# A change to a kernel

A Trainium2 kernel in raw Bass. Each change is traced through the code before it is run; then its result is given, and at the end why.

## The inputs

The reference program's inputs, by name, type and shape:

~~~text
x: float32 [16, 256, 32, 32]
L0_conv_Wp: float32 [768, 256]
L0_conv_bp: float32 [768]
L0_conv_Wo: float32 [256, 256]
L0_conv_bo: float32 [256]
L1_conv_norm_w: float32 [256]
L1_conv_norm_b: float32 [256]
L1_conv_qkv_w: float32 [768, 256]
L1_conv_proj_w: float32 [256, 256]
L1_conv_proj_b: float32 [256]
~~~

## The kernel

This version passes the check below. Parts that the changes do not touch are left out, as marked.

~~~python
import numpy as np
import concourse.bass as bass
import concourse.mybir as mybir
from contextlib import ExitStack
F32 = mybir.dt.float32
F32R = mybir.dt.float32r
ALU = mybir.AluOpType
ACT = mybir.ActivationFunctionType
AX = mybir.AxisListType
P = 128
B, C, HW = 16, 256, 32 * 32
HEADS, D = 4, 64
CC = C // P
JT = HW // P
HALF = 512
IT = HALF // P
# ... lines 17 to 19 left out
Q_SCALE = D ** -0.5
L1_SCALE = C ** -0.5
LEAD = 6
LAG = 2
PRO, BODY, LAST = "prologue", "body", "last"
LOOPS = B - 1
def heads(*hs):
    return [("H", h, c) for h in hs for c in range(2)]
L1_UNITS = [("L", 0, 1), ("L", 0, 0)]
REST_UNITS = [("H", 2, 1)] + heads(3)
NEXT_TILES = [(REST_UNITS[i // IT], i % IT) for i in range(LEAD)]
def tiles_of(units, gen):
    return [(u, it, gen) for u in units for it in range(IT)]
SCHEDULE = {
    PRO: (9 + LEAD, None,
        {0: "w0", 1: "w1", 2: "w2", 3: "K0", 4: "Q0", 5: "w3", 6: "w4", 7: "w5", 8: "Va", 9: "Vb", 14: "Q1", 16: "K1"},
# ... lines 36 to 48 stand in the diff
    units = {PRO: first_units, BODY: REST_UNITS + first_units + L1_UNITS, LAST: REST_UNITS + L1_UNITS}[kind]
    lead_in, gap, fill, stat, do = SCHEDULE[kind]
    real = tiles_of(units, 0)
    order = [None] * lead_in + real
# ... lines 53 to 62 left out
SLOTS = {k: make_slots(k) for k in (PRO, BODY, LAST)}
# ... lines 64 to 68 left out
def finished(slots, s):
    return [slots[k]["tile"][0] for k in value_slots(slots, s) if slots[k]["tile"][1] == IT - 1]
def ring_order(kind):
    out = []
    for sl in SLOTS[kind]:
# ... lines 74 to 87 stand in the diff
    u, it, _ = slots[k]["tile"]
    return [(u, 2 * it), (u, 2 * it + 1)]
def order_of(pick):
    return {k: pick(k) for k in (PRO, BODY, LAST)}
def done_fills(kind, skip=()):
# ... lines 93 to 96 left out
NO_HI = ("W0", "W1")
ORDER = {
    "ring_full": order_of(ring_order),
    "t_full": order_of(lambda k: per_slot(k, lambda sl, s: jts(sl, s) if sl[s]["tile"] else [])),
# ... lines 101 to 111 stand in the diff
    "acc_done": order_of(lambda k: per_slot(k, finished)),
    "split_hi": order_of(lambda k: tasks(k, ("x0", "x1", "y0", "y1", "VS", "O0", "O1a", "O1b", "h0", "h1"))),
    "split_lo": order_of(lambda k: tasks(k, ("x0", "x1", "y0", "y1", "O0", "O1a", "O1b", "h0", "h1"))),
    "v3_lo": order_of(lambda k: tasks(k, ("VS",))),
# ... lines 116 to 122 left out
class At:
    def __init__(self, kind, n):
        self.kind, self.n = kind, n
    def base(self, name):
        o = ORDER[name]
        if self.kind == PRO:
            return 0
        if self.kind == BODY:
            return self.n * len(o[BODY]) + len(o[PRO])
        return LOOPS * len(o[BODY]) + len(o[PRO]) - len([k for k in o[BODY] if k in NEXT_X])
    def back(self, name, key):
        before = [BODY] if self.kind == LAST else [PRO, BODY]
        found = {len(ORDER[name][k]) - ORDER[name][k].index(key) - 1 for k in before}
        assert len(found) == 1, (name, key, found)
        return found.pop()
    def of(self, name, key, previous=False):
# ... lines 139 to 145 stand in the diff
        if tile in ORDER[name][self.kind]:
            return self.of(name, tile)
        return self.of(name, (tile[0], tile[1], 1), previous=True)
    def of_unit(self, name, u):
        if (u, 0) in ORDER[name][self.kind]:
            return self.of(name, (u, 0))
        return self.of(name, (u, 1), previous=True)
    def ring_buffer(self, key):
        first = 0 if self.kind == PRO else len(ORDER["ring_full"][PRO])
        return (first + ORDER["ring_full"][self.kind].index(key)) % 2
def build_program(nc, x, Wp, bp, Wo, bo, norm_w, norm_b, qkv_w, proj_w, proj_b, out):
    x_t = x.rearrange("b (cc p) h w -> b cc p (h w)", p=P)
    out_t = out.rearrange("b (cc p) h w -> b cc p (h w)", p=P)
    ctx = ExitStack()
    with ctx:
        def sb(name, shape, dt=F32):
# ... lines 162 to 167 stand in the diff
        chan_lo = sb("chan_lo", [P, CC, HW], F32R)
        q_st = sb("q_st", [P, HEADS, HW], F32R)
# ... lines 170 to 176 stand in the diff
        og_hi = sb("og_hi", [P, CC, HW], F32R)
        og_lo = sb("og_lo", [P, CC, HW], F32R)
        v1_hi = sb("v1_hi", [P, JT, C], F32R)
        v1_lo = sb("v1_lo", [P, JT, C], F32R)
# ... lines 181 to 183 left out
        wo_lo = sb("wo_lo", [P, CC, C], F32R)
        a_hi = sb("a_hi", [P, CC, C], F32R)
        a_lo = sb("a_lo", [P, CC, C], F32R)
        b_hi = sb("b_hi", [P, CC, C], F32R)
# ... lines 188 to 199 stand in the diff
        varp = sb("varp", [P, CC])
        mhalf = sb("mhalf", [P, CC])
        rstd = sb("rstd", [P, CC])
        ga = sb("ga", [P, CC])
# ... lines 204 to 209 stand in the diff
        pj_t = probs[:, 5, 0:2 * C].rearrange("p (a c) -> p a c", c=C)
        rows = nc.dram_tensor("rden_rows", [2, HALF], F32, kind="Internal").ap()
        ring = [ctx.enter_context(nc.psum_tensor(f"ring{i}", [P, HW], F32)) for i in range(2)]
        tbank = [ctx.enter_context(nc.psum_tensor(f"tbank{i}", [P, HALF], F32)) for i in range(2)]
# ... lines 214 to 228 stand in the diff
        stored = sem("stored")
        wp_loaded, w_loaded, vec_loaded, const_made, bias_scaled = sem("wp_loaded"), sem("w_loaded"), sem("vec_loaded"), sem("const_made"), sem("bias_scaled")
        K_COPIES, Q_COPIES = 6, 3
        CHAIN = 3
        block = ctx.enter_context(nc.Block())
        def buf(unit, it):
            return unit[2] * IT + it
        def row_of(kind, u):
            if u[2] == 1:
                return rden_row[:, :]
            if u in (("H", 3, 0), ("H", 0, 0)):
# ... lines 240 to 248 stand in the diff
            return x_stage[:, :] if pair == 1 else o_f[:, 0, :]
        def stage_tasks(sl, kind, n):
            return [d for d in sl["do"] if not (final_pass(kind, n) and d in NEXT_X)]
        def attention_part(name):
            half = "ab".find(name[2:]) if name[2:] else None
            return int(name[1]), slice(0, HW) if half is None else slice(half * HALF, (half + 1) * HALF)
        def image_passes(kind, n):
            return 0 if kind == PRO else n if kind == BODY else LOOPS
# ... lines 257 to 261 left out
        def projections(kind, n):
            return 1 if kind == PRO else n + 2
        def sp_part(sp, kind, n):
# ... lines 265 to 268 left out
            def copy(dst, src, done):
                sp.dma_start(dst, src).then_inc(done, 16)
# ... lines 271 to 310 left out
            def spread_row(u, gen=0, reuse=None):
                sp.wait_ge(rden_unit, at.of("rden_unit", (u, gen)))
                row, cols = rows[u[2]].rearrange("(t p) -> p t", p=P), u[2] * IT
                sp.dma_start(row[:, 0:2], rden[:, cols:cols + 2], allow_slow_non_contiguous=True).then_inc(row_sent, 16)
                if reuse:
                    sp.wait_ge(S[reuse[0]], at.of(*reuse))
                sp.dma_start(row[:, 2:4], rden[:, cols + 2:cols + 4], allow_slow_non_contiguous=True).then_inc(row_sent, 16)
                sp.wait_ge(row_sent, 32 * at.of("rden_unit", (u, gen)))
                part = row_rows(u)
                sp.dma_start(row_of(kind, u)[part, :], rows[u[2]:u[2] + 1].to_broadcast([part.stop - part.start, HALF])
                             ).then_inc(row_back[u[2]], 16)
# ... lines 322 to 329 left out
            H21, H30, H31, H00, H01, H10, H11, H20 = REST_UNITS + heads(0, 1) + [("H", 2, 0)]
            if kind == PRO:
# ... lines 332 to 340 left out
                sp.wait_ge(split_lo, at.of("split_lo", "y0"))
# ... lines 342 to 345 left out
            elif kind == BODY:
# ... lines 347 to 354 left out
                duplicate_k(1)
                spread_row(H10, reuse=("ring_full", (H11, IT - 1, 0)))
                if another:
                    sp.wait_ge(split_lo, at.of("split_lo", "h1"))
# ... lines 359 to 378 stand in the diff
        def pe_part(pe, kind, n):
            at = At(kind, n)
            slots = SLOTS[kind]
            ring_keys = ORDER["ring_full"][kind]
            def products(dst, terms, start=True, stop=True):
                for i, (lhs, rhs) in enumerate(terms):
                    last = nc.tensor.matmul(dst, lhs, rhs, start=start and i == 0,
                                            stop=stop and i == len(terms) - 1)
                return last
            def take_ring(key):
                i = ring_keys.index(key)
                if i >= 2:
                    old, previous = ring_keys[i - 2], False
                elif kind == PRO:
                    return ring[at.ring_buffer(key)]
                else:
# ... lines 395 to 402 stand in the diff
            def scores(tile):
                (layer, h, c), it, gen = tile
                dst = take_ring(tile)
                q = slice((c * IT + it) * P, (c * IT + it + 1) * P)
                if layer == "H":
                    if c == 0 and it == 0 and h % 2 == 0:
                        pe.wait_ge(lo_done, at.of("lo_done", f"K{h // 2}"))
                        pe.wait_ge(k_dup[h // 2], projections(kind, n) * K_COPIES * 16)
                        pe.wait_ge(q_moved[h // 2], projections(kind, n) * Q_COPIES * 16)
# ... lines 412 to 415 left out
                else:
                    if tile[0] == L1_UNITS[0] and it == 0:
                        pe.wait_ge(lo_done, at.of("lo_done", "g1"))
# ... lines 419 to 423 left out
                last.then_inc(ring_full, 1)
            def by_channel(dst, w_hi, w_lo, a_h, a_l):
                for j in range(2):
                    cols = slice(j * HALF, (j + 1) * HALF)
# ... lines 428 to 437 left out
                return last
            def filler(name):
                dst = take_ring(name)
# ... lines 441 to 458 stand in the diff
                            (raw_l1[:, a, m * P:(m + 1) * P], raw_l1[:, 2 + a, :]) for a in range(2)])
                elif name == "w5":
                    pe.wait_ge(lo_done, at.of("lo_done", "w3"))
# ... lines 462 to 464 left out
                elif name[0] in "QK":
                    t, pair = "QK".index(name[0]), int(name[1])
                    if kind == PRO:
                        pe.wait_ge(lo_done, at.of("lo_done", "w1"))
                        pe.wait_ge(split_hi, at.of("split_hi", "x1"))
                        pe.wait_ge(split_lo, at.of("split_lo", "x1"))
                    elif name == "K0":
                        pe.wait_ge(split_hi, at.base("split_hi"))
                        pe.wait_ge(split_lo, at.base("split_lo"))
                    cols = slice(pair * P, (pair + 1) * P)
# ... lines 475 to 479 left out
                elif name[0] == "W":
                    pe.wait_ge(split_hi, at.of("split_hi", "O1b"))
                    pe.wait_ge(split_lo, at.of("split_lo", "O1b"))
                    cols = slice(int(name[1]) * P, (int(name[1]) + 1) * P)
                    last = by_channel(dst, [wo_hi[:, cc, cols] for cc in range(CC)],
                                      [wo_lo[:, cc, cols] for cc in range(CC)], og_hi, og_lo)
                elif name[0] == "g":
                    pe.wait_ge(split_hi, at.of("split_hi", "h1"))
                    pe.wait_ge(split_lo, at.of("split_lo", "h1"))
                    cols = slice(int(name[1]) * P, (int(name[1]) + 1) * P)
# ... lines 490 to 494 left out
                last.then_inc(ring_full, 1)
            def stat(name):
                if name == "bo":
                    pe.wait_ge(vec_loaded, 10 * 16)
                    pe.wait_ge(lo_done, at.of("lo_done", "w2"))
                    for m in range(CC):
                        last = products(acc[1][:, m:m + 1], [
                            (w[:, cc, m * P:(m + 1) * P].bitcast(F32), bias0[:, 2, cc:cc + 1])
                            for cc in range(CC) for w in (wo_hi, wo_lo)])
                    last.then_inc(stat_full, 1)
# ... lines 505 to 529 stand in the diff
                for u, jt in jts(slots, s):
                    i = ORDER["t_full"][kind].index((u, jt))
                    first, final = jt == 0, jt == JT - 1
                    if first:
                        k = order.index(u)
                        if u[0] == "L":
                            pe.wait_ge(acc_done, at.base("acc_done") + k)
                        elif kind != PRO and k < 2:
                            pe.wait_ge(acc_done, at.base("acc_done"))
                        elif k >= 2:
# ... lines 540 to 547 stand in the diff
                            pe.wait_ge(v3_lo, at.base("v3_lo"))
                        if u == L1_UNITS[0]:
                            pe.wait_ge(lo_done, at.of("lo_done", "vb"))
                    pe.wait_ge(thi_done, at.base("t_full") + i + 1)
                    hi, lo = pt_hi[:, jt % 4, :], pt_lo[:, jt % 4, :]
                    if u[0] == "H":
                        v = v_st[:, u[1], jt, :]
                        nc.tensor.matmul(acc[u[2]][:, :], v, hi, start=first, stop=False)
                        pe.wait_ge(tlo_done, at.base("t_full") + i + 1)
                        last = nc.tensor.matmul(acc[u[2]][:, :], v, lo, start=False, stop=final)
                    else:
# ... lines 559 to 562 left out
                        pe.wait_ge(tlo_done, at.base("t_full") + i + 1)
# ... lines 564 to 584 left out
        def act_part(act, kind, n):
            at = At(kind, n)
            slots = SLOTS[kind]
            def upper(dst, src, **kw):
                return nc.scalar.activation(dst, src, ACT.Identity, **kw)
            def exponent(tile):
                u, it, _ = tile
# ... lines 592 to 598 stand in the diff
                act.wait_ge(ring_full, at.of("ring_full", name))
                if name in ("w0", "w1"):
                    cc = int(name[1])
# ... lines 602 to 611 left out
                elif name[0] in "QK":
                    t, pair = "QK".index(name[0]), int(name[1])
                    dst = (q_st, k_hh)[t]
                    if kind == PRO:
                        if name == "K0":
                            act.wait_ge(vec_loaded, 10 * 16)
                            nc.scalar.activation(bias0[:, 0, :], bias0[:, 0, :], ACT.Copy,
                                                 scale=Q_SCALE).then_inc(bias_scaled, 1)
# ... lines 620 to 648 left out
            def task(name):
                if name[0] in "xy":
# ... lines 651 to 655 left out
                    upper(chan_hi[:, cc, :], stage_of(name)).then_inc(split_hi, 1)
                elif name == "VS":
                    if kind == BODY:
                        act.wait_ge(pv_done, at.of("pv_done", (("H", 3, 1), JT - 1)))
                    act.wait_ge(hi_done, at.of("hi_done", "Vb"))
                    upper(v_st[:, HEADS - 1, :, 0:D],
                          x_stage[:, 0:JT * D].rearrange("p (j d) -> p j d", d=D)).then_inc(split_hi, 1)
                elif name[0] == "O":
                    if name == "O0":
                        act.wait_ge(o_scaled, at.of("o_scaled", ("H", 1, 1)))
                        if kind == BODY:
                            act.wait_ge(ring_full, at.of("ring_full", (L1_UNITS[1], IT - 1, 0)))
                    else:
                        act.wait_ge(o_scaled, at.of("o_scaled", ("H", 3, "ab".index(name[2]))))
                    pair, cols = attention_part(name)
                    upper(og_hi[:, pair, cols], o_f[:, pair, cols]).then_inc(split_hi, 1)
                elif name in ("s0", "s1"):
                    m = int(name[1])
                    act.wait_ge(stat_taken, at.of("stat_taken", "G1"))
                    if m == 1:
                        act.wait_ge(stats_done, at.of("stats_done", "s0"))
                    nc.scalar.activation(o_f[:, 1, :], resid[:, m, :], ACT.Square, bias=ngm[:, m:m + 1],
# ... lines 678 to 687 stand in the diff
                    return
                act.wait_ge(pv_done, at.of("pv_done", (u, JT - 1)))
                if h == 0 and c == 0:
                    act.wait_ge(q_moved[0], projections(kind, n) * Q_COPIES * 16)
                if h == 2 and c == 0 and kind == BODY:
# ... lines 693 to 698 stand in the diff
                for u in [] if last_slot else done:
                    take_lower(u)
                if sl["tile"]:
                    for u, jt in jts(slots, s):
                        i = ORDER["t_full"][kind].index((u, jt))
                        act.wait_ge(t_full, at.base("t_full") + i + 1)
                        if i >= 4 or kind != PRO:
                            act.wait_ge(pv_done, at.base("t_full") + i + 1 - 4)
# ... lines 707 to 719 stand in the diff
            def lower(dst, src, hi, scale=None, bias=None):
                if scale is None and bias is None:
                    return nc.vector.tensor_tensor(dst, src, hi.bitcast(F32), ALU.subtract)
# ... lines 723 to 725 left out
            def fill_lo(name):
                src = ring[at.ring_buffer(name)]
                if name in NO_HI:
                    dve.wait_ge(ring_full, at.of("ring_full", name))
# ... lines 730 to 740 left out
                elif name == "w4":
                    last = lower(a_lo[:, :, :], src[:, 0:2 * C].rearrange("p (t c) -> p t c", t=2), a_hi[:, :, :],
                                 scale=L1_SCALE)
# ... lines 744 to 760 left out
                elif name[0] == "V":
                    half = "ab".index(name[1])
                    jt = slice(half * JT // 2, (half + 1) * JT // 2)
# ... lines 764 to 766 left out
                elif name[0] == "W":
                    m = int(name[1])
                    dve.wait_ge(resid_loaded, (image_passes(kind, n) + 1) * CC * 16)
                    last = nc.vector.scalar_tensor_tensor(resid[:, m, :], src[:, :], vecs[:, 0, m:m + 1],
# ... lines 771 to 774 left out
                else:
                    half = "ab".index(name[1])
                    jt = slice(half * JT // 2, (half + 1) * JT // 2)
# ... lines 778 to 784 stand in the diff
                elif name == "G1":
                    nc.vector.tensor_scalar(ngm[:, :], src[:, 0:CC], -1.0, None, ALU.mult).then_inc(stat_taken, 1)
                else:
                    nc.vector.tensor_scalar(varp[:, :], src[:, 0:CC], EPS, None, ALU.add).then_inc(stat_taken, 1)
            def task(name):
                if name == "VS":
# ... lines 791 to 831 stand in the diff
                for u in done if urgent else []:
                    take_result(u)
                if sl["stat"]:
                    take_stat(sl["stat"])
                if sl["tile"]:
                    for u, jt in jts(slots, s):
# ... lines 838 to 862 stand in the diff
                                   pattern=[[-GSIZE, P // GSIZE], [0, GSIZE]], channel_multiplier=1).then_inc(const_made, 1)
                pool.wait_ge(const_made, 4)
# ... lines 865 to 923 stand in the diff
            if gen == 1:
                units = [t[0] for t in (sl["tile"] for sl in SLOTS[at.kind]) if t and t[1] == 0]
                old = units[REST_UNITS.index(u) - 2]
                act.wait_ge(t_full, at.of("t_full", (old, JT - 1)))
# ... lines 928 to 930 left out
            if k >= 0:
                act.wait_ge(t_full, at.of("t_full", (units[k], JT - 1)))
            elif at.kind != PRO:
# ... lines 934 to 942 stand in the diff
            whole(sp, sp_part)
        @block.gpsimd
        def _(pool):
# ... lines 946 to 976 left out
~~~

## The check

Each version is built for the chip and then run in the instruction-level simulator with its race detector on. The run must end, and the outputs must be finite and agree with the reference within bounds. A version can fail by a data race, a semaphore race, a deadlock, NaN or inf, wrong values, a read of memory that it has not written, or a refusal by the build. The simulator fills memory that was never written with NaN and refuses most reads of bytes that still belong to an earlier tile. The race detector takes semaphore waits and drains, with what follows from them, as order. Queue order serves between TensorE's matmuls and transposes, except in the row-tile case below; on another engine it does not order a compute instruction's write after an earlier compute instruction's read, whatever the distance. It also counts as data races, when nothing orders them, two engines on one PSUM bank and 32-partition quadrant, reads included; two matmuls from different row tiles of one tiling mode into one bank and quadrant; and two Pool instructions in which different Q7 cores both read or both write the same 16 partitions, the cores being counted from each operand's start partition. A wait on an engine's compute instruction covers its earlier compute instructions. Most reads of SBUF or PSUM bytes last written under another tensor's name are refused, padding included.

## Change 1, to the kernel above

~~~diff
--- before.py
+++ after.py
@@ -36,13 +36,13 @@
         {10: "bo"},
         {0: ["x0", "x1"], 13: ["VS"], 20: ["y0"], 24: ["y1"], 33: ["O0"]}),
     BODY: (0, None,
-        {0: "K0", 1: "Q0", 7: "Va", 9: "Vb", 15: "W0", 16: "W1", 18: "Q1", 19: "K1", 22: "g0", 23: "g1", 26: "va", 30: "vb"},
-        {17: "G1", 19: "G2"},
-        {10: ["O1a"], 14: ["O1b"], 15: ["VS"], 17: ["s0"], 18: ["s1"], 19: ["m0", "h0"], 20: ["m1", "h1"], 34: ["y0"], 37: ["y1"], 38: ["O0"]}),
+        {0: "K0", 1: "Q0", 7: "Va", 9: "Vb", 16: "W0", 17: "W1", 18: "Q1", 19: "K1", 23: "g0", 24: "g1", 26: "va", 30: "vb"},
+        {18: "G1", 20: "G2"},
+        {11: ["O1a"], 14: ["VS"], 15: ["O1b"], 18: ["s0"], 19: ["s1"], 20: ["m0", "h0"], 21: ["m1", "h1"], 34: ["y0"], 37: ["y1"], 38: ["O0"]}),
     LAST: (0, (12, 14),
-        {14: "W0", 15: "W1", 18: "g0", 19: "g1", 20: "va", 22: "vb"},
-        {16: "G1", 17: "G2"},
-        {10: ["O1a"], 13: ["O1b"], 16: ["s0", "s1"], 17: ["m0", "m1", "h0", "h1"]}),
+        {15: "W0", 16: "W1", 19: "g0", 20: "g1", 21: "va", 23: "vb"},
+        {17: "G1", 18: "G2"},
+        {11: ["O1a"], 14: ["O1b"], 17: ["s0", "s1"], 18: ["m0", "m1", "h0", "h1"]}),
 }
 def make_slots(kind):
     first_units = heads(0, 1) + [("H", 2, 0)]
@@ -74,14 +74,23 @@
         out += [sl["fill"]] if sl["fill"] else []
         out += [sl["score"]] if sl["score"] else []
     return out
-def softmax_tile(kind, s):
+def softmax_tiles(kind, s):
     if s == 0:
-        return None if kind == PRO else (*NEXT_TILES[-1], 0)
-    return SLOTS[kind][s - 1]["score"]
+        return []
+    last = [SLOTS[kind][s]["score"]] if s == len(SLOTS[kind]) - 1 else []
+    return [t for t in [SLOTS[kind][s - 1]["score"]] + last if t]
+def norm_tiles(kind, s, late):
+    if late:
+        return [t for t in softmax_tiles(kind, s) if t[0][0] == "L" and t[1] == IT - 1]
+    return [t for t in softmax_tiles(kind, s - 1) if t[0][0] == "L" and t[1] != IT - 1] if s else []
+def rden_units(kind, s=None):
+    if s is None:
+        return [r for k in range(len(SLOTS[kind])) for r in rden_units(kind, k)]
+    return [(t[0], t[2]) for t in softmax_tiles(kind, s) if t[0][0] == "H" and t[1] == IT - 1]
 def softmax_order(kind):
-    return [t for t in (softmax_tile(kind, s) for s in range(len(SLOTS[kind]))) if t]
-def rden_units(kind):
-    return [(t[0], t[2]) for t in softmax_order(kind) if t[1] == IT - 1]
+    return [t for s in range(len(SLOTS[kind])) for t in softmax_tiles(kind, s)]
+def norm_order(kind):
+    return [t for s in range(len(SLOTS[kind])) for late in (False, True) for t in norm_tiles(kind, s, late)]
 def per_slot(kind, of):
     return [x for s in range(len(SLOTS[kind])) for x in of(SLOTS[kind], s)]
 def jts(slots, k):
@@ -101,11 +110,12 @@
     "pv_done": order_of(lambda k: per_slot(k, lambda sl, s: [j for v in value_slots(sl, s) for j in jts(sl, v)])),
     "max_done": order_of(softmax_order),
     "exp_done": order_of(softmax_order),
+    "rden_done": order_of(norm_order),
+    "norm_done": order_of(norm_order),
     "rden_unit": order_of(lambda k: rden_units(k)),
     "row_back0": order_of(lambda k: [r for r in rden_units(k) if r[0][2] == 0]),
     "row_back1": order_of(lambda k: [r for r in rden_units(k) if r[0][2] == 1]),
     "o_scaled": order_of(lambda k: [u for u in per_slot(k, finished) if u[0] == "H"]),
-    "part_done": order_of(lambda k: [(u, m) for u in per_slot(k, finished) if u[0] == "L" for m in range(CC)]),
     "hi_done": order_of(lambda k: done_fills(k, NO_HI)),
     "lo_done": order_of(done_fills),
     "acc_lower": order_of(lambda k: [u for u in per_slot(k, finished) if u[0] == "H"]),
@@ -139,7 +149,7 @@
         if previous:
             return self.base(name) - self.back(name, key)
         order = ORDER[name][self.kind]
-        if self.kind == BODY and isinstance(self.n, int):
+        if self.kind == BODY and isinstance(self.n, int) and self.n == LOOPS - 1:
             order = [k for k in order if k not in NEXT_X]
         return self.base(name) + order.index(key) + 1
     def of_tile(self, name, tile):
@@ -162,6 +172,9 @@
             return ctx.enter_context(nc.sbuf_tensor(name, shape, dt))
         def sem(name):
             return ctx.enter_context(nc.semaphore(name))
+        probs_at = (nc.sbuf_base + 31) // 32 * 32
+        probs = sb("probs", [P, 2 * IT, HW])
+        probs_word = nc.alloc_sbuf_tensor_at("probs_word", [P, 2 * IT, HW], F32R, offset=probs_at)
         x_stage = sb("x_stage", [P, HW])
         resid = sb("resid", [P, CC, HW])
         chan_hi = sb("chan_hi", [P, CC, HW], F32R)
@@ -170,7 +183,6 @@
         k_hh = sb("k_hh", [P, HEADS, HW], F32R)
         k_ll = sb("k_ll", [P, HEADS, HW], F32R)
         v_st = sb("v_st", [P, HEADS, JT, 2 * D], F32R)
-        probs = sb("probs", [P, 2 * IT, HW])
         pt_hi = sb("pt_hi", [P, 4, HALF], F32R)
         pt_lo = sb("pt_lo", [P, 4, HALF], F32R)
         o_f = sb("o_f", [P, CC, HW])
@@ -188,12 +200,13 @@
         b_lo = sb("b_lo", [P, CC, C], F32R)
         bias0 = sb("bias0", [P, 3, CC])
         vecs = sb("vecs", [P, 4, CC])
-        ident = sb("ident", [P, P])
         gmean = sb("gmean", [P, P])
+        ident_word = sb("ident_word", [P, P], F32R)
         negmax = sb("negmax", [P, 2 * IT])
         den = sb("den", [P, 2 * IT])
         rden = sb("rden", [P, 2 * IT])
         rden_row = sb("rden_row", [P, HALF])
+        ident = rden_row[:, 0:P]
         csum = sb("csum", [P, CC])
         ngm = sb("ngm", [P, CC])
         spread = sb("spread", [P, CC])
@@ -204,6 +217,9 @@
         gam = sb("gam", [P, CC])
         gb = sb("gb", [P, CC])
         raw_wp = probs[:, 0:2, :].rearrange("p a (b c) -> p (a b) c", c=C)
+        word_wp = probs_word[:, 0:2, :].rearrange("p a (b c) -> p (a b) c", c=C)
+        word_wo = probs_word[:, 2, 0:2 * C].rearrange("p (a c) -> p a c", c=C)
+        word_pj = probs_word[:, 2, 2 * C:4 * C].rearrange("p (a c) -> p a c", c=C)
         raw_wo = probs[:, 2, 0:2 * C].rearrange("p (a c) -> p a c", c=C)
         raw_pj = probs[:, 2, 2 * C:4 * C].rearrange("p (a c) -> p a c", c=C)
         raw_l1 = probs[:, 3:5, :].rearrange("p a (b c) -> p (a b) c", c=C)
@@ -214,15 +230,15 @@
         acc = [ctx.enter_context(nc.psum_tensor(f"acc{i}", [P, HALF], F32)) for i in range(2)]
         S = {name: sem(name) for name in ORDER}
         ring_full, t_full, pv_done = S["ring_full"], S["t_full"], S["pv_done"]
-        max_done, exp_done, rden_unit = S["max_done"], S["exp_done"], S["rden_unit"]
+        max_done, exp_done, rden_done = S["max_done"], S["exp_done"], S["rden_done"]
+        norm_done, rden_unit, o_scaled = S["norm_done"], S["rden_unit"], S["o_scaled"]
         row_back, row_sent = (S["row_back0"], S["row_back1"]), sem("row_sent")
-        o_scaled, part_done = S["o_scaled"], S["part_done"]
         hi_done, lo_done, acc_lower, acc_done = S["hi_done"], S["lo_done"], S["acc_lower"], S["acc_done"]
         split_hi, split_lo, v3_lo, h_done = S["split_hi"], S["split_lo"], S["v3_lo"], S["h_done"]
         stat_full, stat_taken = S["stat_full"], S["stat_taken"]
         stats_done, affine_done = S["stats_done"], S["affine_done"]
         thi_done, tlo_done = sem("thi_done"), sem("tlo_done")
-        chain = sem("chain")
+        chain, ident_made = sem("chain"), sem("ident_made")
         x_loaded, resid_loaded = sem("x_loaded"), sem("resid_loaded")
         k_dup = [sem("k_dup0"), sem("k_dup1")]
         q_moved = [sem("q_moved0"), sem("q_moved1")]
@@ -240,9 +256,9 @@
                 return resid[:, 0, 0:HALF] if kind == PRO else x_stage[:, HALF:HW]
             return q_st[:, 1, 0:HALF].bitcast(F32)
         def row_rows(u):
-            return slice(0, P) if u[0] == "L" else slice(D * (u[1] % 2), D * (u[1] % 2) + D)
+            return slice(D * (u[1] % 2), D * (u[1] % 2) + D)
         def final_pass(kind, n):
-            return kind == BODY and isinstance(n, int)
+            return kind == BODY and isinstance(n, int) and n == LOOPS - 1
         def stage_of(name):
             return o_f[:, 1, :] if name in ("x1", "h0") else x_stage[:, :]
         def lower_q(pair):
@@ -359,20 +375,16 @@
                     load_x(image, 0)
                 spread_row(H11, reuse=("o_scaled", H01))
                 spread_row(H20, reuse=("o_scaled", H10))
-                spread_row(L1_UNITS[0], reuse=("o_scaled", H11))
                 if another:
                     sp.wait_ge(split_lo, at.of("split_lo", "y0"))
                     load_x(image, 1)
-                spread_row(L1_UNITS[1], reuse=("o_scaled", H20))
                 store(L1_UNITS[0])
-                spread_row(H21, 1)
+                spread_row(H21, 1, reuse=("o_scaled", H11))
                 store(L1_UNITS[1])
             else:
                 spread_row(H30)
                 load_residual(B - 1)
                 spread_row(H31, reuse=("o_scaled", H21))
-                spread_row(L1_UNITS[0], reuse=("o_scaled", H31))
-                spread_row(L1_UNITS[1])
                 store(L1_UNITS[0])
                 store(L1_UNITS[1])
                 sp.wait_ge(stored, (B * 4 + 1) * 16)
@@ -395,8 +407,6 @@
                     old, previous = ORDER["ring_full"][BODY][i - 2], True
                 if isinstance(old, str):
                     pe.wait_ge(lo_done, at.of("lo_done", old))
-                elif previous and old[:2] == NEXT_TILES[-1]:
-                    pe.wait_ge(exp_done, at.of("exp_done", (*old[:2], 0)))
                 else:
                     pe.wait_ge(exp_done, at.of("exp_done", old, previous))
                 return ring[at.ring_buffer(key)]
@@ -441,18 +451,19 @@
                 if name in ("w0", "w1"):
                     if name == "w0":
                         pe.wait_ge(wp_loaded, 6 * 16)
+                        pe.wait_ge(ident_made, 1)
                         pe.wait_ge(const_made, 5)
                     cc = int(name[1])
                     for t in range(6):
-                        last = nc.tensor.transpose(dst[:, t * P:(t + 1) * P], raw_wp[:, t, cc * P:(cc + 1) * P], ident[:, :])
+                        last = nc.tensor.transpose(dst[:, t * P:(t + 1) * P].bitcast(F32R), word_wp[:, t, cc * P:(cc + 1) * P], ident_word[:, :])
                 elif name in ("w2", "w3"):
                     if name == "w2":
                         pe.wait_ge(w_loaded, 3 * 16)
-                    raw = raw_wo if name == "w2" else raw_pj
+                    raw = word_wo if name == "w2" else word_pj
                     for cc in range(CC):
                         for a in range(2):
-                            last = nc.tensor.transpose(dst[:, cc * C + a * P:cc * C + (a + 1) * P],
-                                                       raw[:, a, cc * P:(cc + 1) * P], ident[:, :])
+                            last = nc.tensor.transpose(dst[:, cc * C + a * P:cc * C + (a + 1) * P].bitcast(F32R),
+                                                       raw[:, a, cc * P:(cc + 1) * P], ident_word[:, :])
                 elif name == "w4":
                     for m in range(CC):
                         last = products(dst[:, m * C:(m + 1) * C], [
@@ -505,25 +516,26 @@
                     return
                 if name == "G1":
                     pe.wait_ge(lo_done, at.of("lo_done", "W1"))
-                    pe.wait_ge(acc_done, at.of("acc_done", ("H", 3, 1)))
+                    pe.wait_ge(acc_done, at.of("acc_done", ("H", 0, 0) if kind == BODY else ("H", 3, 0)))
                     moving = csum[:, :]
                 else:
-                    if kind == BODY:
-                        pe.wait_ge(acc_done, at.of("acc_done", ("H", 0, 0)))
                     pe.wait_ge(stats_done, at.of("stats_done", "s1"))
                     moving = spread[:, :]
-                products(acc[1 if name == "G1" else 0][:, 0:CC], [(gmean[:, :], moving)]).then_inc(stat_full, 1)
+                products(acc[0][:, 0:CC], [(gmean[:, :], moving)]).then_inc(stat_full, 1)
             def transposes(s):
                 u, it, _ = slots[s]["tile"]
                 if it == 0:
-                    pe.wait_ge(exp_done, at.of_tile("exp_done", (u, IT - 1, 0)))
+                    if u[0] == "L":
+                        pe.wait_ge(norm_done, at.of("norm_done", (u, IT - 1, 0)))
+                    else:
+                        pe.wait_ge(exp_done, at.of_tile("exp_done", (u, IT - 1, 0)))
                 for u, jt in jts(slots, s):
                     i = ORDER["t_full"][kind].index((u, jt))
                     if i >= 2 or kind != PRO:
                         pe.wait_ge(tlo_done, at.base("t_full") + i - 1)
                     for q in range(IT):
-                        last = nc.tensor.transpose(tbank[jt % 2][:, q * P:(q + 1) * P],
-                                                   probs[:, buf(u, q), jt * P:(jt + 1) * P], ident[:, :])
+                        last = nc.tensor.transpose(tbank[jt % 2][:, q * P:(q + 1) * P].bitcast(F32R),
+                                                   probs_word[:, buf(u, q), jt * P:(jt + 1) * P], ident_word[:, :])
                     last.then_inc(t_full, 1)
             def values(s):
                 order = ORDER["acc_done"][kind]
@@ -540,8 +552,8 @@
                             pe.wait_ge(acc_done, at.base("acc_done") + k - 1)
                         if u == ("H", 0, 0):
                             pe.wait_ge(lo_done, at.of("lo_done", "Vb"))
-                        if u == ("H", 0, 1):
-                            pe.wait_ge(stat_taken, at.of("stat_taken", "G1" if kind == BODY else "bo"))
+                        if u == ("H", 0, 1) and kind == PRO:
+                            pe.wait_ge(stat_taken, at.of("stat_taken", "bo"))
                         if u == ("H", 1, 0) and kind == BODY or u == L1_UNITS[0] and kind == LAST:
                             pe.wait_ge(stat_taken, at.of("stat_taken", "G2"))
                         if u == ("H", 3, 0):
@@ -592,7 +604,7 @@
                 act.wait_ge(max_done, at.of("max_done", tile))
                 free_probs(act, at, tile)
                 b = buf(u, it)
-                nc.scalar.activation(probs[:, b, :], ring[ring_of(at, tile)][:, :], ACT.Exp, bias=negmax[:, b:b + 1],
+                nc.scalar.activation(probs[:, b, :], ring[at.ring_buffer(tile)][:, :], ACT.Exp, bias=negmax[:, b:b + 1],
                                      accum_out=den[:, b:b + 1]).then_inc(exp_done, 1)
             def fill_hi(name):
                 src = ring[at.ring_buffer(name)]
@@ -678,10 +690,12 @@
                                          accum_out=spread[:, m:m + 1]).then_inc(stats_done, 1)
                 elif name in ("h0", "h1"):
                     cc = int(name[1])
-                    act.wait_ge(h_done, at.of("h_done", f"m{cc}"))
-                    if kind == BODY and cc == 0:
-                        act.wait_ge(ring_full, at.of("ring_full", "K1"))
-                    upper(chan_hi[:, cc, :], stage_of(name)).then_inc(split_hi, 1)
+                    if cc == 0:
+                        act.wait_ge(affine_done, at.of("affine_done", "affine"))
+                        if kind == BODY:
+                            act.wait_ge(ring_full, at.of("ring_full", "K1"))
+                    upper(chan_hi[:, cc, :], resid[:, cc, :], bias=gb[:, cc:cc + 1],
+                          scale=ga[:, cc:cc + 1]).then_inc(split_hi, 1)
             def take_lower(u):
                 layer, h, c = u
                 if layer == "L":
@@ -693,6 +707,9 @@
                     act.wait_ge(split_lo, at.of("split_lo", "h1"))
                 nc.scalar.activation(o_f[D * (h % 2):D * (h % 2) + D, h // 2, c * HALF:(c + 1) * HALF],
                                      acc[c][D:2 * D, :], ACT.Identity).then_inc(acc_lower, 1)
+            if kind == PRO:
+                act.wait_ge(const_made, 3)
+                upper(ident_word[:, :], ident).then_inc(ident_made, 1)
             for s, sl in enumerate(slots):
                 done = finished(slots, s)
                 last_slot = s == len(slots) - 1
@@ -707,13 +724,14 @@
                         upper(pt_hi[:, jt % 4, :], tbank[jt % 2][:, :]).then_inc(thi_done, 1)
                 for u in done if last_slot else []:
                     take_lower(u)
-                tile = softmax_tile(kind, s)
-                if tile:
+                for tile in softmax_tiles(kind, s)[:1]:
                     exponent(tile)
                 if sl["fill"] and sl["fill"] not in NO_HI:
                     fill_hi(sl["fill"])
                 for name in stage_tasks(sl, kind, n):
                     task(name)
+                for tile in softmax_tiles(kind, s)[1:]:
+                    exponent(tile)
         def dve_part(dve, kind, n):
             at = At(kind, n)
             slots = SLOTS[kind]
@@ -778,7 +796,7 @@
                     last = lower(v1_lo[:, jt, :], src[:, :].rearrange("p (j c) -> p j c", c=C), v1_hi[:, jt, :])
                 last.then_inc(lo_done, 1)
             def take_stat(name):
-                src = acc[0 if name == "G2" else 1]
+                src = acc[1 if name == "bo" else 0]
                 dve.wait_ge(stat_full, at.of("stat_full", name))
                 if name == "bo":
                     nc.vector.tensor_tensor(vecs[:, 0, :], src[:, 0:CC], vecs[:, 0, :], ALU.add).then_inc(stat_taken, 1)
@@ -791,41 +809,38 @@
                     dve.wait_ge(split_hi, at.of("split_hi", "VS"))
                     stage = x_stage[:, 0:JT * D].rearrange("p (j d) -> p j d", d=D)
                     lower(v_st[:, HEADS - 1, :, D:2 * D], stage, v_st[:, HEADS - 1, :, 0:D]).then_inc(v3_lo, 1)
-                elif name in ("m0", "m1"):
-                    cc = int(name[1])
-                    if cc == 1:
-                        if kind == BODY:
-                            dve.wait_ge(q_moved[1], projections(kind, n) * Q_COPIES * 16)
-                    else:
-                        dve.wait_ge(affine_done, at.of("affine_done", "affine"))
-                    nc.vector.tensor_scalar(stage_of(f"h{cc}"), resid[:, cc, :], ga[:, cc:cc + 1], gb[:, cc:cc + 1],
-                                            ALU.mult, ALU.add).then_inc(h_done, 1)
             def take_result(u):
                 layer, h, c = u
                 cols = slice(c * HALF, (c + 1) * HALF)
                 if layer == "H":
-                    dve.wait_ge(row_back[c], 16 * at.of_unit(f"row_back{c}", u))
                     dve.wait_ge(acc_lower, at.of("acc_lower", u))
                     rows = slice(D * (h % 2), D * (h % 2) + D)
                     o = o_f[rows, h // 2, cols]
                     nc.vector.tensor_tensor(o, acc[c][0:D, :], o, ALU.add).then_inc(acc_done, 1)
                 else:
-                    dve.wait_ge(row_back[c], 16 * at.of_unit(f"row_back{c}", u))
                     dve.wait_ge(pv_done, at.of("pv_done", (u, JT - 1)))
                     for m in range(CC):
-                        nc.vector.tensor_tensor(acc[m][:, :], acc[m][:, :], row_of(kind, u), ALU.mult).then_inc(part_done, 1)
-                    for m in range(CC):
-                        dve.wait_ge(part_done, at.of("part_done", (u, m)))
                         last = nc.vector.scalar_tensor_tensor(resid[:, m, cols], acc[m][:, :], vecs[:, 3, m:m + 1],
                                                               resid[:, m, cols], ALU.add, ALU.add)
                     last.then_inc(acc_done, 1)
+            def maximum(tile):
+                b = buf(*tile[:2])
+                dve.wait_ge(ring_full, at.of("ring_full", tile))
+                nc.vector.tensor_reduce(negmax[:, b:b + 1], ring[at.ring_buffer(tile)][:, :], axis=AX.X, op=ALU.max,
+                                        negate=True).then_inc(max_done, 1)
+            def reciprocal(tile):
+                b = buf(*tile[:2])
+                dve.wait_ge(exp_done, at.of("exp_done", tile))
+                if tile[1] == 0:
+                    name = f"row_back{tile[0][2]}"
+                    rows_before = [r for r in ORDER[name][kind] if r[1] == 0]
+                    dve.wait_ge(S[name], 16 * at.of(name, rows_before[-1]))
+                nc.vector.reciprocal(rden[:, b:b + 1], den[:, b:b + 1]).then_inc(rden_done, 1)
             for s, sl in enumerate(slots):
-                tile = softmax_tile(kind, s)
-                if tile:
-                    b = buf(*tile[:2])
-                    dve.wait_ge(ring_full, ring_value(at, tile))
-                    nc.vector.tensor_reduce(negmax[:, b:b + 1], ring[ring_of(at, tile)][:, :], axis=AX.X, op=ALU.max,
-                                            negate=True).then_inc(max_done, 1)
+                for tile in softmax_tiles(kind, s)[:1]:
+                    maximum(tile)
+                for tile in norm_tiles(kind, s, False):
+                    reciprocal(tile)
                 done = finished(slots, s)
                 urgent = s + 1 < len(slots) and any(
                     slots[v]["tile"][0][0] == "L" for v in value_slots(slots, s + 1)) or ("H", 3, 1) in done
@@ -838,25 +853,30 @@
                         i = ORDER["t_full"][kind].index((u, jt))
                         dve.wait_ge(thi_done, at.base("t_full") + i + 1)
                         lower(pt_lo[:, jt % 4, :], tbank[jt % 2][:, :], pt_hi[:, jt % 4, :]).then_inc(tlo_done, 1)
+                for tile in softmax_tiles(kind, s)[1:]:
+                    maximum(tile)
                 for u in [] if urgent else done:
                     take_result(u)
                 if sl["fill"]:
                     fill_lo(sl["fill"])
                 for name in stage_tasks(sl, kind, n):
                     task(name)
-                tile = softmax_tile(kind, s)
-                if tile and tile[1] == IT - 1:
-                    cols = slice(buf(tile[0], 0), buf(tile[0], 0) + IT)
-                    dve.wait_ge(exp_done, at.of("exp_done", tile))
+                for tile in norm_tiles(kind, s, True):
+                    reciprocal(tile)
+                for u, gen in rden_units(kind, s):
+                    cols = slice(buf(u, 0), buf(u, 0) + IT)
+                    dve.wait_ge(exp_done, at.of("exp_done", (u, IT - 1, gen)))
+                    if kind != PRO or u not in (("H", 0, 0), ("H", 0, 1)):
+                        dve.wait_ge(row_back[u[2]], 16 * (at.of(f"row_back{u[2]}", (u, gen)) - 1))
                     nc.vector.reciprocal(rden[:, cols], den[:, cols]).then_inc(rden_unit, 1)
         def pool_part(pool, kind, n):
             at = At(kind, n)
             slots = SLOTS[kind]
             if kind == PRO:
-                pool.memset(ident[:, :], 0.0).then_inc(const_made, 1)
+                pool.memset(ident, 0.0).then_inc(const_made, 1)
                 pool.memset(gmean[:, :], 1.0 / (GSIZE * HW)).then_inc(const_made, 1)
                 pool.wait_ge(const_made, 2)
-                pool.affine_select(out=ident[:, :], in_=ident[:, :], compare_op=ALU.not_equal, fill=1.0, base=0,
+                pool.affine_select(out=ident, in_=ident, compare_op=ALU.not_equal, fill=1.0, base=0,
                                    pattern=[[-1, P]], channel_multiplier=1).then_inc(const_made, 1)
                 g = gmean[:, :].rearrange("p (g c) -> p g c", c=GSIZE)
                 pool.affine_select(out=g, in_=g, compare_op=ALU.is_ge, fill=0.0, base=0,
@@ -865,59 +885,70 @@
                 pool.affine_select(out=g, in_=g, compare_op=ALU.is_ge, fill=0.0, base=GSIZE - 1,
                                    pattern=[[GSIZE, P // GSIZE], [0, GSIZE]], channel_multiplier=-1).then_inc(const_made, 1)
             behind = (split_lo, at.base("split_lo")) if kind != PRO else None
-            halves = False
+            halves = kind != PRO and {BODY: False, LAST: False}[kind]
+            def full_width():
+                nonlocal halves
+                if halves:
+                    pool.wait_ge(*behind)
+                halves = False
             for s, sl in enumerate(slots):
+                for tile in norm_tiles(kind, s, False) + norm_tiles(kind, s, True):
+                    full_width()
+                    b = buf(*tile[:2])
+                    pool.wait_ge(rden_done, at.of("rden_done", tile))
+                    pool.tensor_tensor(probs[:, b, :], probs[:, b, :], rden[:, b:b + 1].to_broadcast([P, HW]), ALU.mult).then_inc(norm_done, 1)
+                    behind = (norm_done, at.of("norm_done", tile))
+                if sl["stat"] == "G2":
+                    steps = [(rstd, varp, mhalf, ALU.pow), (ga, rstd, vecs[:, 1, :], ALU.mult),
+                             (gam, ngm, ga, ALU.mult), (gb, vecs[:, 2, :], gam, ALU.add)]
+                    full_width()
+                    pool.wait_ge(stat_taken, at.of("stat_taken", "G2"))
+                    for i, (dst, a, b, op) in enumerate(steps):
+                        if i:
+                            pool.wait_ge(chain, image_passes(kind, n) * CHAIN + i)
+                        pool.tensor_tensor(dst[:, :], a[:, :], b[:, :], op).then_inc(
+                            chain if i < CHAIN else affine_done, 1)
+                    behind = (affine_done, at.of("affine_done", "affine"))
+                for name in stage_tasks(sl, kind, n):
+                    if name in ("m0", "m1"):
+                        cc = int(name[1])
+                        full_width()
+                        if cc == 0:
+                            pool.wait_ge(affine_done, at.of("affine_done", "affine"))
+                        elif kind == BODY:
+                            pool.wait_ge(q_moved[1], projections(kind, n) * Q_COPIES * 16)
+                        pool.tensor_scalar(stage_of(f"h{cc}"), resid[:, cc, :], ga[:, cc:cc + 1], gb[:, cc:cc + 1],
+                                           ALU.mult, ALU.add).then_inc(h_done, 1)
+                        behind = (h_done, at.of("h_done", name))
+                    elif name[0] in "xyOh":
+                        if name[0] == "O":
+                            cc, cols = attention_part(name)
+                            hi, lo, src = og_hi, og_lo, o_f[:, cc, cols]
+                        else:
+                            cc, cols = int(name[1]), slice(0, HW)
+                            hi, lo, src = chan_hi, chan_lo, stage_of(name)
+                        full_width()
+                        pool.wait_ge(split_hi, at.of("split_hi", name))
+                        if name[0] == "h":
+                            pool.wait_ge(h_done, at.of("h_done", f"m{cc}"))
+                        pool.tensor_tensor(lo[:, cc, cols], src, hi[:, cc, cols].bitcast(F32),
+                                           ALU.subtract).then_inc(split_lo, 1)
+                        behind = (split_lo, at.of("split_lo", name))
                 for u in finished(slots, s):
                     if u[0] == "H":
                         part = row_rows(u)
                         o = o_f[part, u[1] // 2, u[2] * HALF:(u[2] + 1) * HALF]
                         if behind:
                             pool.wait_ge(*behind)
-                        if kind != PRO and s < 6:
-                            pool.wait_ge(o_scaled, at.base("o_scaled"))
+                        pool.wait_ge(row_back[u[2]], 16 * at.of_unit(f"row_back{u[2]}", u))
                         pool.wait_ge(acc_done, at.of("acc_done", u))
                         pool.tensor_tensor(o, o, row_of(kind, u)[part, :], ALU.mult).then_inc(o_scaled, 1)
                         behind, halves = (o_scaled, at.of("o_scaled", u)), True
-                if sl["stat"] == "G2":
-                    steps = [(rstd, varp, mhalf, ALU.pow), (ga, rstd, vecs[:, 1, :], ALU.mult),
-                             (gam, ngm, ga, ALU.mult), (gb, vecs[:, 2, :], gam, ALU.add)]
-                    if halves:
-                        pool.wait_ge(*behind)
-                    pool.wait_ge(stat_taken, at.of("stat_taken", "G2"))
-                    behind, halves = (affine_done, at.of("affine_done", "affine")), False
-                    for i, (dst, a, b, op) in enumerate(steps):
-                        if i:
-                            pool.wait_ge(chain, image_passes(kind, n) * CHAIN + i)
-                        pool.tensor_tensor(dst[:, :], a[:, :], b[:, :], op).then_inc(
-                            chain if i < CHAIN else affine_done, 1)
-                for name in stage_tasks(sl, kind, n):
-                    if name[0] in "xyOh":
-                        if name[0] == "O":
-                            cc, cols = attention_part(name)
-                            hi, lo, src = og_hi, og_lo, o_f[:, cc, cols]
-                        else:
-                            cc, cols = int(name[1]), slice(0, HW)
-                            hi, lo, src = chan_hi, chan_lo, stage_of(name)
-                        if halves:
-                            pool.wait_ge(*behind)
-                        pool.wait_ge(split_hi, at.of("split_hi", name))
-                        behind, halves = (split_lo, at.of("split_lo", name)), False
-                        pool.tensor_tensor(lo[:, cc, cols], src, hi[:, cc, cols].bitcast(F32),
-                                           ALU.subtract).then_inc(split_lo, 1)
         def ring_back(at, key):
             before = [BODY] if at.kind == LAST else [PRO, BODY]
             found = {len(ORDER["ring_full"][k]) - ORDER["ring_full"][k].index(key) - 1
                      for k in before if key in ORDER["ring_full"][k]}
             return min(found)
-        def ring_value(at, tile):
-            if tile in ORDER["ring_full"][at.kind]:
-                return at.of("ring_full", tile)
-            return at.of("ring_full", (tile[0], tile[1], 1), previous=True)
-        def ring_of(at, tile):
-            if tile in ORDER["ring_full"][at.kind]:
-                return at.ring_buffer(tile)
-            first = 0 if at.kind == PRO else len(ORDER["ring_full"][PRO])
-            return (first - 1 - at.back("ring_full", (tile[0], tile[1], 1))) % 2
         def free_probs(act, at, tile):
             done = ORDER["t_full"][at.kind]
             u, it, gen = tile
@@ -934,9 +965,8 @@
                 act.wait_ge(t_full, at.base("t_full") + (k + 1) * JT)
         def whole(engine, part):
             part(engine, PRO, 0)
-            with engine.Fori(0, LOOPS - 1) as n:
+            for n in range(LOOPS):
                 part(engine, BODY, n)
-            part(engine, BODY, LOOPS - 1)
             part(engine, LAST, B - 1)
         @block.sync
         def _(sp):
~~~

### Trace

1. The diff, hunk by hunk.
- SCHEDULE: moves W, g, G1, G2, O1, VS, s, m and h slots in BODY and LAST.
- Slot helpers: `softmax_tiles`, `norm_tiles` and `rden_units`; the last slot can hold two tiles.
- ORDER: adds `rden_done` and `norm_done`, drops `part_done`.
- `At.of`, `final_pass`: the shortened order applies only at n = 14.
- SBUF: `probs` moves first; `probs_word` (F32R) lies at the same offset; `ident` becomes `rden_row[:, 0:P]`; `ident_word` is new.
- Views `word_wp`, `word_wo`, `word_pj`; semaphore `ident_made`.
- SP: the row spreads for L go, and H21 gets a reuse wait.
- PE: transposes read `probs_word` and `ident_word`; G1 and G2 use acc[0]; `norm_done` wait.
- ACT: h0/h1 are computed from resid; ident_word is made.
- DVE: m0/m1 leave, `reciprocal` arrives, L has no row multiply.
- Pool: normalises L tiles, takes m0/m1, reordered waits.
- Loop: `Fori` becomes a Python loop of 15 trips.

2. Schedule and statistic banks in BODY. Units run H21, H30, H31, H00, H01, H10, four slots each. H00 holds tile slots 12 to 15 and, with LAG 2, finishes at 17. G1 stands at 18 and waits `acc_done` of H00, which drains acc[0]. H01 uses acc[1]. H10, next on acc[0], starts its values at about slot 22. Does G2 overwrite G1 before it is read? G2 waits `stats_done` s1; ACT's s0 waited `stat_taken` G1. H10 waits `stat_taken` G2. The bank is held by one party at a time. In LAST, G1 waits H30, the last H user of acc[0], and L1_UNITS[0] waits G2. Those waits close both cases.

3. The bias statistic in PRO still uses acc[1]: PE writes `acc[1][:, m:m + 1]`, DVE reads `acc[1 if name == "bo" else 0]`, and H01 waits `"bo"` in PRO. The indices agree.

4. Loop counts. For n = 0 to 13 `final_pass` is false and NEXT_X tasks run; at n = 14 it is true and `of` drops them. LAST's base subtracts them once. A middle trip, n = 7, starts at 7·len(BODY)+len(PRO). All three match.

5. Last-slot tiles. NEXT_TILES has six entries: H21 it 0 to 3, H30 it 0 and 1. The tile of the last slot was handled at slot 0 of the next pass; now DVE runs `maximum` for it and ACT `exponent` at the end of the same pass. Slot 0 returns []. Each tile is therefore handled once, and `take_ring` can use `exp_done` with `previous` directly. No wait refers forward to a later pass.

6. L normalisation. ACT writes probs and den; DVE waits `exp_done` and writes rden; Pool waits `rden_done` and multiplies in place; PE waits `norm_done` of it 3 before it == 0. Could DVE overwrite rden while Pool reads it? The next owner of buffers 4 to 7 is H21 gen 1. Its exp waits `t_full` of the old L unit, those transposes wait `norm_done`, and DVE waits that exp. SP's earlier DMA reads of rden are covered by `dve.wait_ge(S[name], 16 * ...)`. Removing the row multiply is then arithmetically consistent, since each query row is already divided by its own den.

7. h tasks. Pool's m0 writes `o_f[:,1,:]`, where ACT's s1 wrote Square. m0 waits `affine_done`, which follows G2 and hence s1. ACT reads ga and gb after the same semaphore. Pool's subtraction waits both `split_hi` and `h_done`. Engine rounding may differ slightly between ACT's fused result and Pool's, but lo is formed against the actual hi, so the error goes into lo.

8. Pool core split. Half-height `o_scaled` operations start at partition 0 or 64, and `full_width` waits on `behind` before a full one. `halves` starts False at the pass end only if the previous operations were full. BODY's L units finish late, and their full-width norms of L precede the end; the final H unit, H20, finishes before them. The waits cover the mixture.

9. The identity. Pool increments `const_made` for memset ident, memset gmean, then the select on ident: 1, 2, 3. ACT waits 3 and reads `ident`; a wait on Pool's instruction covers its earlier ones. `ident_word` is written under its own name with a rounding output, and PE waits `ident_made` 1. `rden_row` is later written by SP only for a c = 1 unit, whose rden depends on scores behind w0, behind `ident_made`. This read is named and ordered correctly.

10. Now the other operand of each transpose. PE reads `word_wp[:, t, ...]`, a view of `probs_word`. Who writes those bytes under the name `probs_word`? The printed writers are `nc.scalar.activation(probs[:, b, :], ...)`, Pool's `probs[:, b, :]`, and the loads waited by `wp_loaded` and `w_loaded`, whose views are `raw_wp`, `raw_wo`, `raw_pj` and `raw_l1`, all of `probs`. The diff changes no load line, and no printed line writes `probs_word`.

11. Do the two names cover the same bytes? `probs_at` is sbuf_base rounded to 32 and `sb("probs", ...)` is the first allocation after it, so both are [128, 8, 1024] of 4 bytes at one offset. So the values would be the right ones. But `probs_word` is a separate tensor made by `alloc_sbuf_tensor_at`, unlike a `bitcast` of probs, which keeps the name. The check says most reads of bytes last written under another tensor's name are refused. At w0 the bytes were last written by the DMA under `probs`; the first transpose reads them as `probs_word`.

12. Might the build stop earlier? F32R in, F32R identity and F32R output by bitcast have matching dtypes, and the separate name hides the unrounded F32 producer from any check on rounding. Nothing printed shows a refusal. Space grows by nothing: `ident` goes, `ident_word` takes its 512 bytes, and `probs_word` overlies.

13. Would steady-state be affected too? `transposes(s)` reads `probs_word[:, buf(u, q), ...]` after ACT wrote `probs`; the same fault recurs in every tile, whatever the schedule.

14. Weighing. Orders, counts and banks in steps 2 to 9 hold on the printed lines. The one certain breach of the stated check is the read of `word_wp` at filler w0, bytes last written as `probs`. It does not depend on timing and comes at the start of the prologue. The forecast is a refused read there; the remaining doubt is whether the deliberate alias is accepted by the simulator.

Verdict before the run: it reads memory that it has not written, or goes out of bounds (chance of passing: 35 in 100).

### Result

The version passed the check. It also gave the right result on a Trainium2 chip.

## Why change 1 passed

A near version failed with a data race:

~~~text
RaceCondition: Single-core race (core 0)
WRITE(rden) without proper synchronization with prior op READ(rden) that updates row_sent to 112, but this WRITE only waited on row_sent >= 96. The prior op is SDMA packets on HWDGE queue of SP (qSPDynamicHW) engines 0,1,2,3,4,5,6,7,8,9,10,11,12,13,14,15 (#50 on engine 0).
Prior Instruction I-121 :  SP DMACopy wait:S[rden_unit]>=4 out=[dt.float32@rden_rows_set+512:[[1, 128], [128, 2], [1, 1]]] in=[dt.float32@rden_set+4:[[8, 128], [1, 2], [1, 1]]] queue=qSPDynamicHW mode=Copy oob_is_err=True cce_op=AluOpType.bypass single_packet=False ant_dge_precooked=True  update:S[row_sent]+=16
[cut]
~~~

From that version to this one:

~~~diff
--- before.py
+++ after.py
@@ -41,5 +41,5 @@
         {11: ["O1a"], 14: ["VS"], 15: ["O1b"], 18: ["s0"], 19: ["s1"], 20: ["m0", "h0"], 21: ["m1", "h1"], 34: ["y0"], 37: ["y1"], 38: ["O0"]}),
     LAST: (0, (12, 14),
-        {15: "W0", 16: "W1", 18: "g0", 19: "g1", 20: "va", 22: "vb"},
+        {15: "W0", 16: "W1", 19: "g0", 20: "g1", 21: "va", 23: "vb"},
         {17: "G1", 18: "G2"},
         {11: ["O1a"], 14: ["O1b"], 17: ["s0", "s1"], 18: ["m0", "m1", "h0", "h1"]}),
@@ -831,5 +831,9 @@
             def reciprocal(tile):
                 b = buf(*tile[:2])
-                dve.wait_ge(exp_done, at.of_tile("exp_done", tile))
+                dve.wait_ge(exp_done, at.of("exp_done", tile))
+                if tile[1] == 0:
+                    name = f"row_back{tile[0][2]}"
+                    rows_before = [r for r in ORDER[name][kind] if r[1] == 0]
+                    dve.wait_ge(S[name], 16 * at.of(name, rows_before[-1]))
                 nc.vector.reciprocal(rden[:, b:b + 1], den[:, b:b + 1]).then_inc(rden_done, 1)
             for s, sl in enumerate(slots):
@@ -863,4 +867,6 @@
                     cols = slice(buf(u, 0), buf(u, 0) + IT)
                     dve.wait_ge(exp_done, at.of("exp_done", (u, IT - 1, gen)))
+                    if kind != PRO or u not in (("H", 0, 0), ("H", 0, 1)):
+                        dve.wait_ge(row_back[u[2]], 16 * (at.of(f"row_back{u[2]}", (u, gen)) - 1))
                     nc.vector.reciprocal(rden[:, cols], den[:, cols]).then_inc(rden_unit, 1)
         def pool_part(pool, kind, n):
~~~

The place most easily broken is the reuse of `rden`. SP's `spread_row` reads it by DMA, while `take_result` on DVE has lost its `row_back` wait to Pool.

The near version shows the gap. `rden_unit` >= 4 names the fourth unit in the prologue, H 1 1, with c = 1. Offset 4 with two columns is the first half of its buffers 4 to 7, and `row_sent` reaches 6·16 + 16 = 112. The DVE side had waited only for 96, three units. The message does not print the write; likely it is the grouped reciprocal of `(H21, 1)`, the next c = 1 unit.

This version adds `dve.wait_ge(row_back[u[2]], 16 * (at.of(...) - 1))`. `row_back1` in the prologue runs H01, H11, (H21, 1), so the wait is 16·2 = 32. SP issues H11's broadcast only after `row_sent` >= 128, so both reads have ended. For L tiles the wait at it 0 names the last gen 0 row of that c: H11 or H20 in BODY, H31 or H30 in LAST.

The rule is the checker's: waits, with what follows from them, give order. The DMA page agrees that only the full completion count orders a dependent access. In the starting kernel DVE's own `row_back` wait in `take_result` likely gave this order. The simulator and a chip run both passed.

The trace in hindsight. The forecast was wrong. Steps 10, 11 and 13 took `word_wp` and `probs_word[:, buf(u, q), ...]` as reads refused for being "last written under another tensor's name". The check's sentence does point that way, but step 11 itself found the same offset, shape and element size, set on purpose through `offset=probs_at`. It then assumed that the refusal covers these reads, though the check says only that most such reads are refused. The passing run shows that it does not cover these transposes' reads of `probs_word`; what admits them is not shown.

Step 6 quoted the L path's `dve.wait_ge(S[name], 16 * ...)` and closed that path, but left its counts unworked. No step visited the grouped H reciprocal with `at.of(...) - 1`, nor asked what replaced the `row_back` wait removed from `take_result`. The printed `spread_row`, with its wait on `row_sent` before the broadcast, would have closed it.

Step 8 misread `halves`: the code sets it False at the start of every pass, whatever came before. PRO ends with H20's half-height `o_scaled`, after `O0`, so the step's premise fails at that boundary. There BODY's first Pool operation is H21's, on the same lower half of the partitions, and sets `halves` True before any full-width one.

Step 14 ranked the alias as certain although the build and simulator treatment of `alloc_sbuf_tensor_at` was unknown.

To carry over. When a wait moves from one engine to another, list every later write on the first engine that relied on it, and find for each a wait covering the DMA reads of the buffer. The check refuses most reads of bytes last written under another tensor's name, not all: such a read, here by a transpose, is weak ground for a certain refusal.
